# A change to a kernel

A Trainium2 kernel in raw Bass. Each change is traced through the code before it is run; then its result is given, and at the end why.

## The inputs

From the reference program:

~~~python
kernel_name = 'mk_hybrid_d1_jaxref_r8_0aa94e'
~~~

The reference program's inputs, by name, type and shape:

~~~text
L0_attn_a_x: float32 [4, 512, 256]
L0_attn_a_wq_down: float32 [192, 256]
L0_attn_a_wq_up: float32 [2048, 192]
L0_attn_a_wq_rope: float32 [1024, 192]
L0_attn_a_q_norm_w: float32 [192]
L0_attn_a_wkv_down: float32 [64, 256]
L0_attn_a_kv_norm_w: float32 [64]
L0_attn_a_wkv_up: float32 [4096, 64]
L0_attn_a_wk_rope: float32 [64, 256]
L0_attn_a_wo: float32 [256, 2048]
L0_attn_b_W_in: float32 [256, 256]
L0_attn_b_W_out: float32 [256, 256]
L0_attn_b_log_A: float32 [32, 8]
L0_attn_b_W_dt: float32 [32, 256]
L0_attn_b_b_dt: float32 [32]
L0_ffn_lut: float32 [16]
L0_ffn_gate_idx: int32 [688, 256]
L0_ffn_up_idx: int32 [688, 256]
L0_ffn_down_idx: int32 [256, 688]
~~~

## The kernel

This version passes the check below. Parts that the changes do not touch are left out, as marked.

~~~python
import concourse.bass as bass
from concourse import mybir
from contextlib import ExitStack
F32 = mybir.dt.float32
F32R = mybir.dt.float32r
BF16 = mybir.dt.bfloat16
I32 = mybir.dt.int32
ALU = mybir.AluOpType
ACT = mybir.ActivationFunctionType
P = 128
BATCH, SEQ, DIM = 4, 512, 256
TB = SEQ // P
CK = DIM // P
HEADS, NOPE, ROPE, DV = 16, 128, 64, 128
QR, KR = 192, 64
QB = QR - P
DOWN = QR + KR + ROPE
G = 4
UNITS = TB * (HEADS // G)
# ... lines 20 to 27 left out
SM_SCALE = float(NOPE + ROPE) ** -0.5
# ... lines 29 to 35 left out
def blocks_before(n):
    if n < 0:
        return blocks_before(UNITS + n) - blocks_before(UNITS)
    return sum(tile_of(m) + 1 for m in range(n))
def step_of(b, nb, step, n, *k):
    if 0 <= n < UNITS:
        step(b, n, *k)
    elif n >= UNITS and nb is not None:
        step(nb, n - UNITS, *k)
def free_after(e, sem, count):
    if not (isinstance(count, int) and count <= 0):
        e.wait_ge(sem, count)
# ... lines 48 to 58 left out
def build(nc, x_in, wq_down, wq_up, wq_rope, q_norm_w, wkv_down, kv_norm_w, wkv_up, wk_rope, wo,
# ... lines 60 to 62 left out
    with ctx:
# ... lines 64 to 77 left out
        cos2 = keep("cos2", [P, TB, ROPE], F32)
        sin2 = keep("sin2", [P, TB, ROPE], F32)
# ... lines 80 to 82 left out
        qn_a = keep("qn_a", [P, 1], F32)
        qn_b = keep("qn_b", [P, 1], F32)
        kvn = keep("kvn", [P, KR], F32)
# ... lines 86 to 107 left out
        wa_hi = r1("wa_hi", [P, HEADS, 2, KR], F32R)
        wa_lo = r1("wa_lo", [P, HEADS, 2, KR], F32R)
        wb_hi = r1("wb_hi", [P, HEADS, 2, KR], F32R)
        wb_lo = r1("wb_lo", [P, HEADS, 2, KR], F32R)
# ... lines 112 to 128 left out
        k_rot = r2("k_rot", [P, TB, ROPE], F32)
# ... lines 130 to 134 left out
        v_hl = r2("v_hl", [P, TB, 2, KR], F32R)
        prep_at = r2.at
        q_tok = r2("q_tok", [P, 2, G, P], F32)
        q_rot = r2("q_rot", [P, G, ROPE], F32)
# ... lines 139 to 143 left out
        pt_lo = r2("pt_lo", [P, 2, G, P], F32R)
        o_a = r2("o_a", [P, 2, G, P], F32R)
        o_b = r2("o_b", [P, 2, G, P], F32R)
        r2f = Arena(nc, r2_at, r2_size)
        silu = r2f("silu", [P, 2, SEQ], F32)
        h_f = r2f("h_f", [P, 2, SEQ], F32)
        xp_hi = r2f("xp_hi", [P, CK, SEQ], F32R)
        xp_lo = r2f("xp_lo", [P, CK, SEQ], F32R)
        sp = r2f("sp", [P, CK, SEQ], F32)
        dts = r2f("dts", [P, CK, SEQ], F32)
        decay = r2f("decay", [P, CK, SEQ], F32)
        ys = r2f("ys", [P, CK, SEQ], F32)
        y_hi = r2f("y_hi", [P, CK, SEQ], F32R)
        y_lo = r2f("y_lo", [P, CK, SEQ], F32R)
        ssm_nat = nc.alloc_sbuf_tensor_at("ssm_nat", [P, 3, CK, DIM], F32, offset=r2_at)
        r2p = Arena(nc, prep_at, late_at - prep_at)
        wqr = r2p("wqr", [P, HEADS // 2, QR + QB], F32)
        dn_nat = r2p("dn_nat", [P, 3, DIM], F32)
        wkn = r2p("wkn", [P, HEADS, KR], F32)
        wv2 = nc.alloc_sbuf_tensor_at("wv2", [P, HEADS, 2, KR], F32, offset=late_at - 4 * G * SEQ)
        wo_t = nc.alloc_sbuf_tensor_at("wo_t", [P, HEADS, DIM], F32, offset=late_at)
        GC = GT * DIM // 11
        hot = r2("hot", [P, GC], F32)
        GU_CHUNKS, DN_CHUNKS = GT * DIM // GC, -(-CK * INTER // GC)
        bank = [nc.alloc_psum_tensor(f"bank{i}", [P, 512], F32) for i in range(8)]
        def sem(name):
            return ctx.enter_context(nc.semaphore(name))
        x_in_s = [sem(f"x_in{b}") for b in range(BATCH)]
        const_in, bias_in, ident_in, tables_in = sem("const_in"), sem("bias_in"), sem("ident_in"), sem("tables_in")
        dnat_in, ssm_in, wkn_in, wv_in, wqr_in, wo_in = (
            sem(n) for n in ("dnat_in", "ssm_in", "wkn_in", "wv_in", "wqr_in", "wo_in"))
        wqu_in = [sem(f"wqu_in{k}") for k in range(2)]
        gu_in, dn_in = sem("gu_in"), sem("dn_in")
        consts = sem("consts")
# ... lines 178 to 183 stand in the diff
        ln_stats, ln_aggr, ln_ref, ln_norm = (
            sem(n) for n in ("ln_stats", "ln_aggr", "ln_ref", "ln_norm"))
        xt_mm, xt_hi_s, xt_lo_s = sem("xt_mm"), sem("xt_hi_s"), sem("xt_lo_s")
        dp_mm, dp_cp, sq, rms_ref, tok = (
            sem(n) for n in ("dp_mm", "dp_cp", "sq", "rms_ref", "tok"))
        at_mm, at_hi, at_lo = sem("at_mm"), sem("at_hi"), sem("at_lo")
        qa_mm, qa_cp, q_rope = sem("qa_mm"), sem("qa_cp"), sem("q_rope")
        qt_mm, qt_hi_s, qt_lo_s = sem("qt_mm"), sem("qt_hi_s"), sem("qt_lo_s")
        s_mm, s_max, s_exp = sem("s_mm"), sem("s_max"), sem("s_exp")
        recip_s, norm_a, norm_d = sem("recip_s"), sem("norm_a"), sem("norm_d")
        pt_mm, pt_hi_s, pt_lo_s, pv_mm = sem("pt_mm"), sem("pt_hi_s"), sem("pt_lo_s"), sem("pv_mm")
        o_hi_s, o_lo_s, y_mm = sem("o_hi_s"), sem("o_lo_s"), sem("y_mm")
        x_add = [sem(f"x_add{layer}") for layer in range(4)]
        class Ffn:
            def __init__(self, name):
                self.gu_mm, self.silu, self.hf, self.hhi, self.hlo, self.dn_mm = (
                    sem(name + n) for n in ("gu_mm", "silu", "hf", "hhi", "hlo", "dn_mm"))
        ffn = {1: Ffn("f1_"), 3: Ffn("f3_")}
        xp_mm, xp_hi_s, xp_lo_s, dt_mm = sem("xp_mm"), sem("xp_hi_s"), sem("xp_lo_s"), sem("dt_mm")
        sp_act, sp_relu, dt_sum, dec_s, scan_s = (
            sem(n) for n in ("sp_act", "sp_relu", "dt_sum", "dec_s", "scan_s"))
        y_hi_s, y_lo_s, so_mm = sem("y_hi_s"), sem("y_lo_s"), sem("so_mm")
        stored = sem("stored")
        block = ctx.enter_context(nc.Block())
        def t_down(c):
            def pe(e, o):
                for r, rows in ((0, P), (1, P), (2, ROPE)):
                    last = nc.tensor.transpose(o[:, r * P:r * P + rows], dn_nat[0:rows, r, c * P:(c + 1) * P],
                                               ident[0:rows, 0:rows])
                return last
            def act(e, o):
                return nc.scalar.copy(down_hi[:, c, :], o[:, 0:DOWN])
            def dve(e, o):
                return nc.vector.tensor_tensor(down_lo[:, c, :], o[:, 0:DOWN], down_hi[:, c, :], ALU.subtract)
            return pe, act, dve
        def split_scaled(o, hi, lo, s):
            def act(e, b):
                return nc.scalar.activation(hi, o(b), ACT.Copy, scale=s[:, 0:1])
            def dve(e, b):
                return nc.vector.scalar_tensor_tensor(out=lo, in0=o(b), scalar=s[:, 0:1],
                                                      in1=hi, op0=ALU.mult, op1=ALU.subtract)
            return act, dve
        def t_nope(part, k):
            hs = slice(8 * k, 8 * k + 8)
            hi, lo, s = ((wa_hi, wa_lo, qn_a), (wb_hi, wb_lo, qn_b))[part]
            def pe(e, o):
                for j in range(8):
                    last = nc.tensor.matmul(o[:, j * KR:(j + 1) * KR], wqu[:, 8 * k + j, part * P:(part + 1) * P],
# ... lines 232 to 235 left out
        def t_rope(part, k):
            hs = slice(8 * k, 8 * k + 8)
            hi, lo, s = ((wa_hi, wa_lo, qn_a), (wb_hi, wb_lo, qn_b))[part]
# ... lines 239 to 245 left out
        def t_wo_t(k):
# ... lines 247 to 252 left out
            def act(e, o):
                return nc.scalar.copy(wo_t[:, 2 * k, :], o[:, 0:DIM])
# ... lines 255 to 257 left out
        def t_ssm(j):
# ... lines 259 to 264 left out
            def act(e, o):
                return nc.scalar.copy(ssm_hi[:, j, :, :], o[:, :].rearrange("p (c n) -> p c n", c=CK))
# ... lines 267 to 270 left out
        def t_vo(k):
# ... lines 272 to 277 left out
            def act(e, o):
                nc.scalar.copy(wo_a[:, 2 * k:2 * k + 2, :], o[:, :].rearrange("p (h n) -> p h n", h=2))
                return nc.scalar.copy(wo_b[KR:P, 2 * k:2 * k + 2, :], o[KR:P, :].rearrange("p (h n) -> p h n", h=2))
            def dve(e, o):
                return nc.vector.tensor_tensor(wo_b[0:KR, 2 * k:2 * k + 2, :],
                                               o[0:KR, :].rearrange("p (h n) -> p h n", h=2),
                                               wo_a[0:KR, 2 * k:2 * k + 2, :], ALU.subtract)
            return pe, act, dve
        def t_gu(c, k):
# ... lines 287 to 294 left out
            def act(e, o):
                return nc.scalar.copy(gu_hi[:, c, c0:c1], o[:, 0:c1 - c0])
# ... lines 297 to 299 left out
        def t_dn(k):
# ... lines 301 to 309 left out
            def act(e, o):
                if not tail:
                    return nc.scalar.copy(dn_hi[:, 2 * k:2 * k + 2, :], o[:, :].rearrange("p (f n) -> p f n", f=2))
                nc.scalar.copy(dn_hi[:, 2 * k, :], o[:, 0:DIM])
                nc.scalar.copy(dn_hi[0:TAIL, FT, :], o[0:TAIL, DIM:2 * DIM])
                return nc.scalar.copy(dn_hi[UP0:UP0 + TAIL, FT, :], o[0:TAIL, DIM:2 * DIM])
# ... lines 316 to 343 left out
        def pe_tasks(e, k0, k1):
            for k in range(k0, k1):
# ... lines 346 to 352 left out
                free_after(e, prep_dve, bank_free(k))
# ... lines 354 to 370 left out
        def rsqrt_step(k, sem_, c0, v, r, t):
# ... lines 372 to 375 left out
            elif k == 1:
                last = e.tensor_scalar(r.bitcast(I32), t.bitcast(I32), -1.0, float(0x5F3759DF), ALU.mult, ALU.add)
            elif k % 3 == 2:
                last = e.tensor_tensor(t, r, r, ALU.mult)
            elif k % 3 == 0:
                last = e.scalar_tensor_tensor(out=t, in0=t, scalar=-0.5, in1=v, op0=ALU.mult, op1=ALU.mult)
            else:
                last = e.scalar_tensor_tensor(out=r, in0=t, scalar=1.5, in1=r, op0=ALU.add, op1=ALU.mult)
            last.then_inc(sem_, 1)
        LN_STEPS = TB + 1 + RSQRT + TB
        def ln_step(k, p, xb):
# ... lines 387 to 402 left out
            elif k < LN_STEPS:
# ... lines 404 to 406 left out
                e.tensor_scalar(xn[:, t, :], rows(t), mv[:, t, 0:1], ln_r[:, t:t + 1],
                                ALU.subtract, ALU.mult).then_inc(ln_norm, 1)
        def dve_ln(p, xb):
            for k in range(LN_STEPS):
                ln_step(k, p, xb)
        def xt_bank(p, c):
            return bank[(6 if isinstance(p, int) and p == 1 else 4) + c]
        def pe_xt(p):
            e = nc.tensor
            e.wait_ge(ln_norm, p * TB + TB)
            e.wait_ge(xt_lo_s, 2 * p)
            for c in range(CK):
                for t in range(TB):
                    last = nc.tensor.transpose(xt_bank(p, c)[:, t * P:(t + 1) * P], xn[:, t, c * P:(c + 1) * P],
                                               ident[:, :])
                last.then_inc(xt_mm, 1)
        def act_xt(p):
            for c in range(CK):
                nc.scalar.wait_ge(xt_mm, 2 * p + c + 1)
                nc.scalar.copy(xt_hi[:, c, :], xt_bank(p, c)[:, :]).then_inc(xt_hi_s, 1)
        def dve_xt(p):
            for c in range(CK):
                nc.vector.wait_ge(xt_hi_s, 2 * p + c + 1)
                nc.vector.tensor_tensor(xt_lo[:, c, :], xt_bank(p, c)[:, :], xt_hi[:, c, :], ALU.subtract)\
                    .then_inc(xt_lo_s, 1)
        def wait_xt(e, p):
            e.wait_ge(xt_hi_s, 2 * p + 2)
            e.wait_ge(xt_lo_s, 2 * p + 2)
        def split_mm(o, pairs, start, stop):
            n = len(pairs)
            for k, (l_hi, l_lo, r_hi, r_lo) in enumerate(pairs):
                nc.tensor.matmul(o, l_hi, r_hi, start=start and k == 0, stop=False)
                nc.tensor.matmul(o, l_hi, r_lo, start=False, stop=False)
                last = nc.tensor.matmul(o, l_lo, r_hi, start=False, stop=stop and k == n - 1)
            return last
        def dve_x_add(layer, b, t, o):
            xr = x[:, bass.ds(b * TB + t, 1), :].rearrange("p a d -> p (a d)")
# ... lines 444 to 449 stand in the diff
        primed = {
            "act": [qa_cp, s_exp, dec_s, y_hi_s, ffn[1].silu, ffn[3].silu],
            "dve": [tok, qt_lo_s, o_lo_s, dt_sum, scan_s, y_lo_s, sp_relu, ffn[1].hf, ffn[3].hf, *x_add],
            "pe": [at_mm, so_mm],
        }
        def prime(e, name):
            for s in primed[name]:
                e.sem_inc(s, 1)
        @block.sync
        def _(sp_):
            xr = x_in.rearrange("b (t p) d -> b p t d", p=P)
            outr = out.rearrange("b (t p) d -> b p t d", p=P)
            sp_.dma_start(ident[:, :], c_ident).then_inc(ident_in, 16)
            sp_.dma_start(x[:, 0:TB, :], xr[0]).then_inc(x_in_s[0], 16)
            sp_.dma_start(dn_nat[:, 0, :], wq_down[0:P, :]).then_inc(dnat_in, 16)
            sp_.dma_start(dn_nat[0:QB, 1, :], wq_down[P:QR, :]).then_inc(dnat_in, 16)
            sp_.dma_start(dn_nat[QB:QB + KR, 1, :], wkv_down[:, :]).then_inc(dnat_in, 16)
            wkr = wk_rope.rearrange("(r two) d -> two r d", two=2)
            for two in range(2):
                sp_.dma_start(dn_nat[32 * two:32 * two + 32, 2, :], wkr[two]).then_inc(dnat_in, 16)
            kvu = wkv_up.rearrange("(h two d) r -> two d h r", h=HEADS, two=2)
            sp_.dma_start(wkn[:, :, :], kvu[0]).then_inc(wkn_in, 16)
            qu = wq_up.rearrange("(h d) q -> d h q", h=HEADS)
            for k in range(2):
                sp_.dma_start(wqu[:, 8 * k:8 * k + 8, 0:QR], qu[:, 8 * k:8 * k + 8, :]).then_inc(wqu_in[k], 16)
            qrr = wq_rope.rearrange("(g hh r two) q -> hh two r g q", hh=2, two=2, r=ROPE // 2)
            for hh in range(2):
                for two in range(2):
                    rows = slice(64 * hh + 32 * two, 64 * hh + 32 * two + 32)
                    sp_.dma_start(wqr[rows, :, 0:QR], qrr[hh, two]).then_inc(wqr_in, 16)
            sp_.dma_start(cos2[:, :, :], c_cos).then_inc(tables_in, 16)
            sp_.dma_start(sin2[:, :, :], c_sin).then_inc(tables_in, 16)
            sp_.dma_start(mask[:, :], c_mask).then_inc(tables_in, 16)
            sp_.dma_start(wo_nat[:, :, :], wo.rearrange("(c p) d -> p c d", p=P)).then_inc(wo_in, 16)
# ... lines 484 to 502 left out
        def _(pool):
# ... lines 504 to 523 left out
            pool.wait_ge(const_in, 16 * 7)
# ... lines 525 to 530 left out
            for idx, w_flat in ((idx_gu[:, :, :].rearrange("p t d -> p (t d)"), w_gu[:, :, :].rearrange("p t d -> p (t d)")),
                                (idx_dn[:, :, :].rearrange("p c f -> p (c f)"), w_dn[:, :])):
                cols = idx.shape[1]
                for c in range(0, cols, GC):
                    n = min(GC, cols - c)
                    w = w_flat[:, c:c + n]
                    for v in range(LUT):
                        dst = hot[:, 0:n] if v else w
                        nc.gpsimd.tensor_scalar(dst, idx[:, c:c + n], float(v), lut[:, v:v + 1],
                                                ALU.is_equal, ALU.mult).then_inc(lut_hot, 1)
# ... lines 541 to 547 left out
        def _(act):
            prime(act, "act")
            act.dma_start(qn_a[:, :], q_norm_w[0:P].unsqueeze(1)).then_inc(const_in, 16)
            for k in range(2):
                act.dma_start(qn_b[k * QB:(k + 1) * QB, :], q_norm_w[P:QR].unsqueeze(1)).then_inc(const_in, 16)
            act.dma_start(kvn[:, :], kv_norm_w.unsqueeze(0).to_broadcast([P, KR])).then_inc(const_in, 16)
            act.dma_start(lut[:, :], lut_in.unsqueeze(0).to_broadcast([P, LUT])).then_inc(const_in, 16)
            for c in range(CK):
                act.dma_start(a_neg[:, c:c + 1], log_a.rearrange("h (e a) -> (h e) a", a=1)[c * P:(c + 1) * P, :])\
                    .then_inc(const_in, 16)
            act.wait_ge(consts, 1)
            nc.scalar.copy(warm[:, :], one[:, :])
            def down_copy(b, t):
                act.wait_ge(dp_mm, b * TB + t + 1)
                if t == 0:
                    act.wait_ge(at_mm, 1 + 3 * b)
                    act.wait_ge(tok, 1 + 14 * b)
                nc.scalar.copy(cd[:, t, :], bank[2 + t % 2][:, 0:DOWN]).then_inc(dp_cp, 1)
                act.wait_ge(dp_cp, b * TB + t + 1)
                for k, (c0, c1) in enumerate(((0, QR), (QR, QR + KR))):
                    nc.scalar.activation(bank[2 + t % 2][:, c0:c1], cd[:, t, c0:c1], ACT.Square,
                                         scale=float(c1 - c0) ** -0.5, accum_out=ms[:, 2 * t + k:2 * t + k + 1])\
                        .then_inc(sq, 1)
            def feature_high(b, k):
                dst, src, _, _ = feature_major[k]
                act.wait_ge(at_mm, 1 + 3 * b + k + 1)
                nc.scalar.copy(dst, src).then_inc(at_hi, 1)
            def exp(b, n, h):
                w = (tile_of(n) + 1) * P
                act.wait_ge(s_max, b * HEADS * TB + G * n + h + 1)
                if h == 0:
                    free_after(act, pt_mm, b * BLOCKS + blocks_before(n - 1))
                nc.scalar.activation(prob[:, n % 2, h, 0:w], bank[2 + h % 2][:, 0:w], ACT.Exp,
                                     bias=bias_m[:, n % 2, h:h + 1], scale=-1.0,
                                     accum_out=den[:, n % 2, h:h + 1]).then_inc(s_exp, 1)
# ... lines 583 to 590 stand in the diff
                nc.scalar.copy(qt_hi[:, n % 2, :, :].rearrange("p h d -> p (h d)"), bank[1][:, :])\
                    .then_inc(qt_hi_s, 1)
            def normalise(b, n, h):
                w = (tile_of(n) + 1) * P
                act.wait_ge(recip_s, 2 * (b * UNITS + n) + 1)
                nc.scalar.activation(prob[:, n % 2, h, 0:w], prob[:, n % 2, h, 0:w], ACT.Copy,
                                     scale=rden[:, n % 2, h:h + 1]).then_inc(norm_a, 1)
            def pt_high(b, n, j):
                if j > tile_of(n):
                    return
                c = blocks_before(n) + j
                act.wait_ge(pt_mm, b * BLOCKS + c + 1)
                free_after(act, pv_mm, b * BLOCKS + c - 1)
                nc.scalar.copy(pt_hi[:, c % 2, :, :].rearrange("p h d -> p (h d)"), bank[4 + c % 2][:, :])\
                    .then_inc(pt_hi_s, 1)
            def out_high(b, n):
                act.wait_ge(pv_mm, b * BLOCKS + blocks_before(n + 1))
                free_after(act, y_mm, b * UNITS + n - 1)
                nc.scalar.copy(o_a[:, n % 2, :, :].rearrange("p h d -> p (h d)"), bank[6][:, :])\
                    .then_inc(o_hi_s, 1)
                nc.scalar.copy(o_b[0:KR, n % 2, :, :].rearrange("p h d -> p (h d)"), bank[6][0:KR, :])\
                    .then_inc(o_hi_s, 1)
            def act_slot(s, b, nb):
                def do(step, n, *k):
                    step_of(b, nb, step, n, *k)
                do(normalise, s - 4, 1)
                do(exp, s - 3, 0)
                do(pt_high, s - 5, 3)
                do(qt_high, s - 2)
                do(exp, s - 3, 1)
                do(pt_high, s - 4, 0)
                do(out_high, s - 5)
                do(exp, s - 3, 2)
                do(pt_high, s - 4, 1)
                do(exp, s - 3, 3)
                if nb is not None and s in (8, 9):
                    down_copy(nb, 2 * (s - 8))
                    down_copy(nb, 2 * (s - 8) + 1)
                if nb is not None and s == 18:
                    feature_high(nb, 2)
                do(q_copy, s)
                if nb is not None and s == 10:
                    act_xt(nb + 1)
                if nb is not None and s == 15:
                    feature_high(nb, 0)
                    feature_high(nb, 1)
                do(normalise, s - 3, 0)
                do(pt_high, s - 4, 2)
            act_xt(0)
            act_tasks(act, D0, N0)
# ... lines 641 to 646 stand in the diff
            act_tasks(act, N0 + 1, W0)
            for k in range(3):
                feature_high(0, k)
            nc.scalar.activation(a_neg[:, :], a_neg[:, :], ACT.Exp).then_inc(a_exp, 1)
            for s in range(LEAD):
                act_slot(s, 0, None)
                act_tasks(act, *early_tasks(s))
                if s == 3:
                    act_xt(1)
            with act.Fori(0, BATCH - 1) as b:
                for s in range(LEAD, UNITS + LEAD):
                    act_slot(s, b, b + 1)
            for s in range(LEAD, UNITS + DEPTH):
                act_slot(s, BATCH - 1, None)
            act.wait_ge(pads, 5)
            act_tasks(act, S0, F1)
            def ffn_act(layer):
                f = ffn[layer]
                n_gu = 2 * FT + 1
                with act.Fori(0, BATCH) as b:
                    def gate(m):
                        act.wait_ge(f.gu_mm, b * n_gu + 2 * m + 1)
                        if m >= 2:
                            act.wait_ge(f.hf, 1 + b * (FT + 1) + m - 1)
                        if m < FT:
                            nc.scalar.activation(silu[:, m % 2, :], bank[m % 2][:, :], ACT.Silu).then_inc(f.silu, 1)
                        else:
                            nc.scalar.activation(silu[UP0:UP0 + TAIL, m % 2, :], bank[m % 2][0:TAIL, :], ACT.Silu)\
                                .then_inc(f.silu, 1)
                    def high(m):
                        act.wait_ge(f.hf, 1 + b * (FT + 1) + m + 1)
                        rows = P if m < FT else TAIL
                        nc.scalar.copy(h_hi[0:rows, m, :], h_f[0:rows, m % 2, :]).then_inc(f.hhi, 1)
                    gate(0)
# ... lines 681 to 693 left out
            def xp_high(b):
                for m in range(CK):
                    act.wait_ge(xp_mm, CK * b + m + 1)
                    nc.scalar.copy(xp_hi[:, m, :], xp_bank(b, m)[:, :]).then_inc(xp_hi_s, 1)
# ... lines 698 to 708 left out
            def y_high(b):
                for m in range(CK):
                    act.wait_ge(scan_s, 1 + CK * b + m + 1)
                    act.wait_ge(so_mm, 1 + TB * b)
                    nc.scalar.copy(y_hi[:, m, :], ys[:, m, :]).then_inc(y_hi_s, 1)
# ... lines 714 to 726 left out
        def _(dve):
# ... lines 728 to 733 left out
            half = ROPE // 2
            TOKEN_STEPS = 1 + RSQRT + 2 * TB + 4
            def token_step(k, b):
                kr = cd[:, :, QR + KR:DOWN]
# ... lines 738 to 744 left out
                elif n < TB:
                    dve.wait_ge(rms_ref, c0 + RSQRT)
                    nc.vector.tensor_scalar(cd[:, n, 0:QR], cd[:, n, 0:QR], rms_r[:, 2 * n:2 * n + 1], None, ALU.mult)\
                        .then_inc(tok, 1)
                elif n < 2 * TB:
                    t = n - TB
                    nc.vector.scalar_tensor_tensor(out=cd[:, t, QR:QR + KR], in0=cd[:, t, QR:QR + KR],
                                                   scalar=rms_r[:, 2 * t + 1:2 * t + 2], in1=kvn[:, :],
                                                   op0=ALU.mult, op1=ALU.mult).then_inc(tok, 1)
                elif n < 2 * TB + 2:
                    a = slice(0, half) if n == 2 * TB else slice(half, ROPE)
                    o = slice(half, ROPE) if n == 2 * TB else slice(0, half)
                    nc.vector.tensor_tensor(k_rot[:, :, a], kr[:, :, o], sin2[:, :, a], ALU.mult).then_inc(tok, 1)
                elif n == 2 * TB + 2:
                    dve.wait_ge(tok, 1 + 14 * b + 10)
                    nc.vector.tensor_tensor(kr, kr, cos2[:, :, :], ALU.mult).then_inc(tok, 1)
                elif n == 2 * TB + 3:
                    dve.wait_ge(tok, 1 + 14 * b + 11)
                    nc.vector.tensor_tensor(kr, kr, k_rot[:, :, :], ALU.add).then_inc(tok, 1)
            def split_values(b):
                kv = cd[:, :, QR:QR + KR]
                nc.vector.tensor_copy(v_hl[:, :, 0, :], kv).then_inc(tok, 1)
                dve.wait_ge(tok, 1 + 14 * b + 13)
                nc.vector.tensor_tensor(v_hl[:, :, 1, :], kv, v_hl[:, :, 0, :], ALU.subtract).then_inc(tok, 1)
            def feature_low(b, k):
                dst_hi, src, dst, hi = feature_major[k]
                dve.wait_ge(at_hi, 3 * b + k + 1)
                nc.vector.tensor_tensor(dst, src, hi, ALU.subtract).then_inc(at_lo, 1)
            def row_max(b, n, h):
                w = (tile_of(n) + 1) * P
                dve.wait_ge(s_mm, b * HEADS * TB + G * n + h + 1)
                free_after(dve, s_exp, 1 + b * HEADS * TB + G * (n - 2) + h + 1)
                settle(n % 2 * G + h)
                nc.vector.tensor_tensor_reduce(out=bank[2 + h % 2][:, 0:w], in0=bank[2 + h % 2][:, 0:w],
                                               in1=mask[:, TB * P - w:TB * P], scale=1.0, scalar=3e38,
                                               op0=ALU.add, op1=ALU.min,
# ... lines 781 to 797 stand in the diff
                dve.wait_ge(qt_hi_s, b * UNITS + n + 1)
                free_after(dve, s_mm, b * HEADS * TB + G * (n - 1))
                nc.vector.tensor_tensor(qt_lo[:, n % 2, :, :].rearrange("p h d -> p (h d)"), bank[1][:, :],
                                        qt_hi[:, n % 2, :, :].rearrange("p h d -> p (h d)"), ALU.subtract)\
                    .then_inc(qt_lo_s, 1)
            def recip(b, n, k):
                dve.wait_ge(s_exp, 1 + b * HEADS * TB + G * n + 2 * k + 2)
                free_after(dve, (norm_a, norm_d)[k], b * 2 * UNITS + 2 * (n - 1))
                nc.vector.reciprocal(rden[:, n % 2, 2 * k:2 * k + 2], den[:, n % 2, 2 * k:2 * k + 2])\
                    .then_inc(recip_s, 1)
            def normalise(b, n, h):
                w = (tile_of(n) + 1) * P
                dve.wait_ge(recip_s, 2 * (b * UNITS + n) + 2)
                nc.vector.tensor_scalar(prob[:, n % 2, h, 0:w], prob[:, n % 2, h, 0:w],
                                        rden[:, n % 2, h:h + 1], None, ALU.mult).then_inc(norm_d, 1)
            def pt_low(b, n, j):
                if j > tile_of(n):
                    return
                c = blocks_before(n) + j
                dve.wait_ge(pt_hi_s, b * BLOCKS + c + 1)
                free_after(dve, pv_mm, b * BLOCKS + c - 1)
                nc.vector.tensor_tensor(pt_lo[:, c % 2, :, :].rearrange("p h d -> p (h d)"), bank[4 + c % 2][:, :],
                                        pt_hi[:, c % 2, :, :].rearrange("p h d -> p (h d)"), ALU.subtract)\
                    .then_inc(pt_lo_s, 1)
            def out_low(b, n):
                dve.wait_ge(o_hi_s, 2 * (b * UNITS + n) + 2)
                nc.vector.tensor_tensor(o_b[KR:P, n % 2, :, :].rearrange("p h d -> p (h d)"), bank[6][0:KR, :],
                                        o_a[0:KR, n % 2, :, :].rearrange("p h d -> p (h d)"), ALU.subtract)\
                    .then_inc(o_lo_s, 1)
            def add_output(b, n):
                if n % (HEADS // G) == HEADS // G - 1:
                    dve.wait_ge(y_mm, b * UNITS + n + 1)
                    dve_x_add(0, b, tile_of(n), bank[7])
            def dve_slot(s, b, nb, early=(0, 0)):
                def do(step, n, *k):
                    step_of(b, nb, step, n, *k)
                def between(k):
                    if nb is None:
                        return
                    if s in (8, 9):
                        if s == 8 and k == 0:
                            dve.wait_ge(x_add[0], 1 + b * TB)
                        ln_step(GAPS * (s - 8) + k, nb + 1, (nb + 1) % BATCH)
                    if s in (10, 11):
                        token_step(GAPS * (s - 10) + k, nb)
                if s >= 2:
                    dve_tasks(dve, *early)
                do(recip, s - 3, 0)
                between(0)
                do(pt_low, s - 4, 1)
                between(1)
                do(add_output, s - 6)
                between(2)
                do(recip, s - 3, 1)
                between(3)
                if nb is not None and s == 18:
                    feature_low(nb, 2)
                do(row_max, s - 2, 0)
                between(4)
                do(normalise, s - 3, 2)
                between(5)
# ... lines 859 to 864 stand in the diff
                between(7)
                do(row_max, s - 2, 1)
                between(8)
                if nb is not None and s == 10:
# ... lines 869 to 875 stand in the diff
                do(qt_low, s - 1)
                between(11)
                do(row_max, s - 2, 2)
                between(12)
                do(pt_low, s - 3, 0)
                do(row_max, s - 2, 3)
# ... lines 882 to 888 stand in the diff
                token_step(k, 0)
            dve_tasks(dve, N0 + 2, W0)
            for k in range(3):
                feature_low(0, k)
            split_values(0)
            dve.wait_ge(a_exp, 1)
            nc.vector.tensor_scalar(a_neg[:, :], a_neg[:, :], -1.0, None, ALU.mult).then_inc(a_ready, 1)
            for s in range(LEAD):
                dve_slot(s, 0, None, early_tasks(s))
                if s == 1:
                    dve.wait_ge(x_in_s[1], 16)
                    dve_ln(1, 1)
                if s == 3:
                    dve_xt(1)
            for b in range(2, BATCH):
                dve.wait_ge(x_in_s[b], 16)
            with dve.Fori(0, BATCH - 1) as b:
                for s in range(LEAD, UNITS + LEAD):
                    dve_slot(s, b, b + 1)
            for s in range(LEAD, UNITS + DEPTH):
                dve_slot(s, BATCH - 1, None)
            dve.wait_ge(y_mm, BATCH * UNITS)
            nc.vector.memset(h_hi[32:64, FT, :].bitcast(F32), 0.0).then_inc(pads, 1)
            nc.vector.memset(dn_hi[32:64, FT, :].bitcast(F32), 0.0).then_inc(pads, 1)
            for r0 in (32, 64):
                nc.vector.memset(dn_lo[r0:min(2 * r0, UP0 + TAIL), FT, :].bitcast(F32), 0.0).then_inc(pads, 1)
            dve.wait_ge(pads, 5)
            dve_tasks(dve, S0, F1)
            def ffn_dve(layer):
                f = ffn[layer]
                n_gu = 2 * FT + 1
                dve.wait_ge(x_add[layer - 1], 1 + BATCH * TB)
                with dve.Fori(0, BATCH) as b:
                    dve.wait_ge(x_add[layer], 1 + b * TB)
# ... lines 923 to 925 left out
                    for m in range(FT + 1):
# ... lines 927 to 932 left out
                        if m < FT:
                            nc.vector.tensor_tensor(h_f[:, m % 2, :], bank[2 + m % 2][:, :], silu[:, m % 2, :],
                                                    ALU.mult).then_inc(f.hf, 1)
                        else:
                            nc.vector.tensor_tensor(h_f[0:TAIL, m % 2, :], bank[m % 2][UP0:UP0 + TAIL, :],
                                                    silu[UP0:UP0 + TAIL, m % 2, :], ALU.mult).then_inc(f.hf, 1)
# ... lines 939 to 965 left out
            def scan(b):
                dve.wait_ge(y_hi_s, 1 + CK * b)
                dve.wait_ge(y_lo_s, 1 + CK * b)
                for m in range(CK):
                    dve.wait_ge(dec_s, 1 + CK * b + m + 1)
                    nc.vector.tensor_tensor_scan(ys[:, m, :], decay[:, m, :], xp_bank(b, m)[:, :], 0.0,
                                                 ALU.mult, ALU.add).then_inc(scan_s, 1)
# ... lines 973 to 997 left out
                if b:
                    scan(b - 1)
                norm(b, TB + 6, LN_STEPS)
                if b < BATCH:
                    dt_relu(b)
                if b:
                    y_low(b - 1)
                if b < BATCH:
                    dve_xt(BATCH * 2 + b + 1)
                if b:
                    for t in range(TB):
                        dve.wait_ge(so_mm, 1 + TB * (b - 1) + t + 1)
                        dve_x_add(2, b - 1, t, xp_bank(b - 1, t % 2))
            ffn_dve(3)
        @block.tensor
        def _(pe):
            prime(pe, "pe")
            pe.wait_ge(ident_in, 16)
            pe_xt(0)
            pe_tasks(pe, D0, N0)
            def down(b, t):
                tt = slice(t * P, (t + 1) * P)
                split_mm(bank[2 + t % 2][:, 0:DOWN],
                         [(xt_hi[:, c, tt], xt_lo[:, c, tt], down_hi[:, c, :], down_lo[:, c, :])
                          for c in range(CK)], True, True).then_inc(dp_mm, 1)
            def to_features(b, k):
                _, o, _, _ = feature_major[k]
                c0, c1 = ((0, P), (P, QR), (QR, DOWN))[k]
                for t in range(TB):
                    last = nc.tensor.transpose(o[:, t * P:(t + 1) * P], cd[:, t, c0:c1], ident[:, :])
                last.then_inc(at_mm, 1)
            def q_up(b, n):
                tt = slice(tile_of(n) * P, (tile_of(n) + 1) * P)
                g = n % (HEADS // G)
# ... lines 1032 to 1037 stand in the diff
                o = bank[0][:, :]
                nc.tensor.matmul(o, qa_hi[:, tt], w(wa_hi), start=True, stop=False)
                nc.tensor.matmul(o, qa_hi[:, tt], w(wa_lo), start=False, stop=False)
                nc.tensor.matmul(o, qa_lo[:, tt], w(wa_hi), start=False, stop=False)
                nc.tensor.matmul(o, qb_hl[:, tt], w(wb_hi), start=False, stop=False)
# ... lines 1043 to 1048 stand in the diff
                last.then_inc(qt_mm, 1)
            def scores(b, n, h):
                w = (tile_of(n) + 1) * P
                if h == 0:
                    pe.wait_ge(qt_hi_s, b * UNITS + n + 1)
                    pe.wait_ge(qt_lo_s, 1 + b * UNITS + n + 1)
                if h == 0 and n == 0:
                    pe.wait_ge(at_hi, 3 * b + 3)
                    pe.wait_ge(at_lo, 3 * b + 3)
                free_after(pe, s_exp, 1 + b * HEADS * TB + G * n + h - 1)
                split_mm(bank[2 + h % 2][:, 0:w],
                         [(qt_hi[:, n % 2, h, :], qt_lo[:, n % 2, h, :], kt_hi[:, 0:w], kt_lo[:, 0:w])],
                         True, True).then_inc(s_mm, 1)
            def p_transpose(b, n, j):
                if j > tile_of(n):
                    return
                c = blocks_before(n) + j
                if j == 0:
                    pe.wait_ge(norm_a, b * 2 * UNITS + 2 * n + 2)
                    pe.wait_ge(norm_d, b * 2 * UNITS + 2 * n + 2)
                free_after(pe, pt_lo_s, b * BLOCKS + c - 1)
                for h in range(G):
                    last = nc.tensor.transpose(bank[4 + c % 2][:, h * P:(h + 1) * P],
                                               prob[:, n % 2, h, j * P:(j + 1) * P], ident[:, :])
                last.then_inc(pt_mm, 1)
            def values(b, n, j):
                if j > tile_of(n):
                    return
                c = blocks_before(n) + j
                if j == 0:
                    pe.wait_ge(o_lo_s, 1 + b * UNITS + n)
                if j == 0 and n == 0:
                    pe.wait_ge(tok, 1 + 14 * b + 14)
                v = v_hl[:, j, :, :].rearrange("p a r -> p (a r)")
# ... lines 1083 to 1088 left out
            def project(b, n):
                g = n % (HEADS // G)
                pe.wait_ge(o_hi_s, 2 * (b * UNITS + n) + 2)
                pe.wait_ge(o_lo_s, 1 + b * UNITS + n + 1)
# ... lines 1093 to 1100 left out
            def pe_slot(s, b, nb):
                def do(step, n, *k):
                    step_of(b, nb, step, n, *k)
                do(values, s - 5, 0)
                do(p_transpose, s - 5, 3)
                if nb is not None and s in (9, 10):
                    pe.wait_ge(sq, 2 * nb * TB + 4 * (s - 8))
                do(scores, s - 3, 1)
                do(values, s - 5, 1)
                if nb is not None and s == 16:
                    pe.wait_ge(at_lo, 3 * nb + 2)
                do(q_transpose, s - 2)
                if nb is not None and s == 11:
                    pe.wait_ge(xt_lo_s, 2 * nb + 4)
                do(p_transpose, s - 4, 0)
                do(values, s - 5, 2)
                do(scores, s - 3, 2)
                do(values, s - 5, 3)
                do(q_up, s)
                do(scores, s - 3, 3)
                do(p_transpose, s - 4, 1)
                do(project, s - 6)
                do(p_transpose, s - 4, 2)
                if nb is not None and s in (8, 9):
                    wait_xt(pe, nb)
                    for k in range(2):
                        pe.wait_ge(s_exp, 1 + b * HEADS * TB + G * (s - 2) + k - 1)
                        down(nb, 2 * (s - 8) + k)
                    pe.wait_ge(sq, 2 * nb * TB + 4 * (s - 8) + 2)
                if nb is not None and s == 18:
                    pe.wait_ge(s_exp, 1 + b * HEADS * TB + G * UNITS - 1)
                    to_features(nb, 2)
                do(scores, s - 2, 0)
                if nb is not None and s == 10:
                    pe.wait_ge(pt_lo_s, b * BLOCKS + blocks_before(s - 3))
                    pe_xt(nb + 1)
                if nb is not None and s == 15:
# ... lines 1138 to 1143 stand in the diff
            pe.wait_ge(prep_act, N0)
            pe.wait_ge(prep_dve, N0)
            down(0, 0)
            down(0, 1)
            pe_tasks(pe, N0, N0 + 1)
            for t in (2, 3):
                pe.wait_ge(sq, 2 * (t - 1))
                down(0, t)
            pe_tasks(pe, N0 + 1, W0)
            pe.wait_ge(prep_act, W0)
            pe.wait_ge(prep_dve, W0)
            pe.wait_ge(sq, 2 * TB)
            pe.wait_ge(tok, 1 + 12)
            for k in range(3):
                to_features(0, k)
            for s in range(LEAD):
                if s == 5:
                    wait_xt(pe, 1)
                if s == 6:
                    pe.wait_ge(prep_act, S0)
                    pe.wait_ge(prep_dve, S0)
                pe_slot(s, 0, None)
                pe_tasks(pe, *early_tasks(s))
                if s == 3:
                    pe.wait_ge(prep_dve, S0)
                    pe_xt(1)
            with pe.Fori(0, BATCH - 1) as b:
                for s in range(LEAD, UNITS + LEAD):
                    pe_slot(s, b, b + 1)
            for s in range(LEAD, UNITS + DEPTH):
                pe_slot(s, BATCH - 1, None)
            pe.wait_ge(x_add[0], 1 + BATCH * TB)
            pe_tasks(pe, S0, F1)
            pe.wait_ge(prep_act, F1)
# ... lines 1178 to 1256 left out
def _constants(np):
# ... lines 1258 to 1260 left out
    inv = (1.0 / np.float32(10000.0) ** (np.arange(0, ROPE, 2, dtype=np.float32) / np.float32(ROPE))).astype(np.float32)
    ang = np.outer(np.arange(SEQ, dtype=np.float32), inv).astype(np.float32)
    c, s = np.cos(ang), np.sin(ang)
    cos2 = np.concatenate([c, c], 1).reshape(TB, P, ROPE).transpose(1, 0, 2)
    sin2 = np.concatenate([-s, s], 1).reshape(TB, P, ROPE).transpose(1, 0, 2)
# ... lines 1266 to 1282 left out
~~~

## The check

Each version is built for the chip and then run in the instruction-level simulator with its race detector on. The run must end, and the outputs must be finite and agree with the reference within bounds. A version can fail by a data race, a semaphore race, a deadlock, NaN or inf, wrong values, a read of memory that it has not written, or a refusal by the build. The simulator fills memory that was never written with NaN and refuses most reads of bytes that still belong to an earlier tile.

## Change 1, to the kernel above

~~~diff
--- before.py
+++ after.py
@@ -178,6 +178,7 @@
         pads = sem("pads")
         a_exp, a_ready = sem("a_exp"), sem("a_ready")
         idx_ready = sem("idx_ready")
+        qn_ready = sem("qn_ready")
         qu_dup, qr_dup, v_dup = sem("qu_dup"), sem("qr_dup"), sem("v_dup")
         lut_hot, lut_sum = sem("lut_hot"), sem("lut_sum")
         prep_mm, prep_act, prep_dve = sem("prep_mm"), sem("prep_act"), sem("prep_dve")
@@ -444,6 +445,8 @@
             nc.vector.tensor_tensor(xr, o[:, 0:DIM], xr, ALU.add).then_inc(x_add[layer], 1)
         def xp_bank(b, m):
             return bank[6 * (b % 2) + m]
+        def heads(o):
+            return o[:, :].rearrange("p (h d) -> p h d", h=G)
         feature_major = ((qa_hi[:, :], bank[0][:, :], qa_lo[:, :], qa_hi[:, :]),
                          (qb_hl[0:QB, :], bank[1][0:QB, :], qb_hl[QB:P, :], qb_hl[0:QB, :]),
                          (kt_hi[:, :], bank[2][:, :], kt_lo[:, :], kt_hi[:, :]))
@@ -583,8 +586,7 @@
             def q_copy(b, n):
                 act.wait_ge(qa_mm, b * UNITS + n + 1)
                 free_after(act, qt_mm, b * UNITS + n - 1)
-                nc.scalar.mul(q_tok[:, n % 2, :, :].rearrange("p h d -> p (h d)"), bank[0][:, :], -SM_SCALE)\
-                    .then_inc(qa_cp, 1)
+                nc.scalar.copy(q_tok[:, n % 2, :, 0:KR], heads(bank[0])[:, :, 0:KR]).then_inc(qa_cp, 1)
             def qt_high(b, n):
                 act.wait_ge(qt_mm, b * UNITS + n + 1)
                 free_after(act, s_mm, b * HEADS * TB + G * (n - 1))
@@ -641,6 +643,9 @@
             down_copy(0, 0)
             down_copy(0, 1)
             act.wait_ge(const_in, 16 * 7)
+            for qn in (qn_a, qn_b):
+                nc.scalar.mul(qn[:, :], qn[:, :], -SM_SCALE).then_inc(qn_ready, 1)
+            act.wait_ge(qn_ready, 2)
             act_tasks(act, N0, N0 + 1)
             down_copy(0, 2)
             down_copy(0, 3)
@@ -781,17 +786,17 @@
                                                accum_out=bias_m[:, n % 2, h:h + 1]).then_inc(s_max, 1)
             def rope_q(b, n):
                 i = tile_of(n)
-                q = q_tok[:, n % 2, :, ROPE:2 * ROPE]
+                q, raw = q_tok[:, n % 2, :, KR:P], heads(bank[0])[:, :, KR:P]
                 cs = cos2[:, i:i + 1, :].to_broadcast([P, G, ROPE])
                 s0 = sin2[:, i:i + 1, 0:half].to_broadcast([P, G, half])
                 s1 = sin2[:, i:i + 1, half:ROPE].to_broadcast([P, G, half])
                 k = b * 4 * UNITS + 4 * n
-                dve.wait_ge(qa_cp, 1 + b * UNITS + n + 1)
+                dve.wait_ge(qa_mm, b * UNITS + n + 1)
+                free_after(dve, qt_mm, b * UNITS + n - 1)
+                nc.vector.tensor_tensor(q, raw, cs, ALU.mult).then_inc(q_rope, 1)
                 free_after(dve, q_rope, k)
-                nc.vector.tensor_tensor(q_rot[:, :, 0:half], q[:, :, half:ROPE], s0, ALU.mult).then_inc(q_rope, 1)
-                nc.vector.tensor_tensor(q_rot[:, :, half:ROPE], q[:, :, 0:half], s1, ALU.mult).then_inc(q_rope, 1)
-                dve.wait_ge(q_rope, k + 2)
-                nc.vector.tensor_tensor(q, q, cs, ALU.mult).then_inc(q_rope, 1)
+                nc.vector.tensor_tensor(q_rot[:, :, 0:half], raw[:, :, half:ROPE], s0, ALU.mult).then_inc(q_rope, 1)
+                nc.vector.tensor_tensor(q_rot[:, :, half:ROPE], raw[:, :, 0:half], s1, ALU.mult).then_inc(q_rope, 1)
                 dve.wait_ge(q_rope, k + 3)
                 nc.vector.tensor_tensor(q, q, q_rot[:, :, :], ALU.add).then_inc(q_rope, 1)
             def qt_low(b, n):
@@ -859,6 +864,7 @@
                 do(normalise, s - 3, 3)
                 between(6)
                 if nb is not None and s == 15:
+                    do(rope_q, s)
                     feature_low(nb, 0)
                     feature_low(nb, 1)
                 do(pt_low, s - 4, 2)
@@ -869,7 +875,8 @@
                     dve_xt(nb + 1)
                 do(pt_low, s - 4, 3)
                 between(9)
-                do(rope_q, s)
+                if nb is None or s != 15:
+                    do(rope_q, s)
                 if s < 2:
                     dve_tasks(dve, *early)
                 between(10)
@@ -882,7 +889,7 @@
                 do(out_low, s - 4)
                 if nb is not None and s == 19:
                     split_values(nb)
-            dve.wait_ge(const_in, 16 * 7)
+            dve.wait_ge(qn_ready, 2)
             dve_tasks(dve, N0, N0 + 2)
             dve.wait_ge(tables_in, 16 * 3)
             for k in range(TOKEN_STEPS):
@@ -1032,6 +1039,7 @@
                 def w(m):
                     return m[:, g * G:(g + 1) * G, :, :].rearrange("p h a r -> p (h a r)")
                 pe.wait_ge(qa_cp, 1 + b * UNITS + n)
+                free_after(pe, q_rope, 4 * (b * UNITS + n) - 1)
                 if n == 0:
                     pe.wait_ge(at_hi, 3 * b + 2)
                     pe.wait_ge(at_lo, 3 * b + 2)
@@ -1043,6 +1051,7 @@
                 nc.tensor.matmul(o, qb_hl[:, tt], w(wb_lo), start=False, stop=True).then_inc(qa_mm, 1)
             def q_transpose(b, n):
                 pe.wait_ge(q_rope, 4 * (b * UNITS + n + 1))
+                pe.wait_ge(qa_cp, 1 + b * UNITS + n + 1)
                 pe.wait_ge(qt_lo_s, 1 + b * UNITS + n)
                 for h in range(G):
                     last = nc.tensor.transpose(bank[1][:, h * P:(h + 1) * P], q_tok[:, n % 2, h, :], ident[:, :])
@@ -1138,6 +1147,7 @@
                     pe.wait_ge(tok, 1 + 14 * nb + 12)
                     pe.wait_ge(qt_lo_s, 1 + b * UNITS + UNITS - 2)
                     pe.wait_ge(qa_cp, 1 + b * UNITS + UNITS)
+                    pe.wait_ge(q_rope, 4 * (b * UNITS + UNITS) - 1)
                     to_features(nb, 0)
                     to_features(nb, 1)
             wait_xt(pe, 0)
~~~

### Trace

1. Hunks in order.
   - New semaphore `qn_ready`.
   - New helper `heads(o)`, a [P, G, 128] view of a bank.
   - ACT `q_copy` copies only columns 0:KR of each head of `bank[0]` to `q_tok`, unscaled.
   - ACT multiplies `qn_a` and `qn_b` by -SM_SCALE, incrementing `qn_ready` twice.
   - DVE `rope_q` reads columns KR:P of `bank[0]` directly, waits on `qa_mm` and `qt_mm`, and its multiply by cosine moves first.
   - In `dve_slot`, `rope_q` at s == 15 moves ahead of `feature_low` when nb is set.
   - DVE start waits `qn_ready` 2.
   - PE `q_up` gains a wait on `q_rope`; `q_transpose` gains `qa_cp`; the s == 15 block gains `q_rope`.

2. Is the scale still applied once? `split_scaled` multiplies by `s[:, 0:1]`, and both `t_nope` and `t_rope` choose `qn_a` or `qn_b`. All parts of wa and wb thus carry -SM_SCALE. The projection and rotary step are linear, so `q_tok` holds the former values up to rounding. The old `mul` is gone, so there is no double scale.

3. Who writes and reads `qn_a` and `qn_b`? The DMAs into `const_in` are 1 + 2 + 1 + 1 + 2 = 7, so `act.wait_ge(const_in, 16 * 7)` covers the loads. The two muls increment `qn_ready`; ACT waits for 2 before tasks from N0, and DVE waits for 2 before its own. The latter also implies const_in 112, so `kvn` stays covered. Whether the omitted Pool lines read `qn_a` cannot be seen.

4. Operand shapes. KR = 64 and P = 128, so `q` and `raw` are [128, 4, 64], as is the broadcast `cs`. Each half is [128, 4, 32]. Each DVE instruction has one PSUM input and one SBUF input, all fp32 and aligned. This is legal, since the second-PSUM-input rule is not touched.

5. `q_rope` counts. With k = 4N for global unit N, the cosine product makes k+1, the two `q_rot` writes make k+2 and k+3, and the add makes k+4.
   - Before `q_rot` is overwritten, the wait for k covers the previous add.
   - The add waits k+3, covering all three inputs.
   - `q_transpose` waits 4(N+1).
   
   All increments come from DVE, a FIFO engine, so no other producer can meet them.

6. Reuse of `q_tok`. At unit n the slot is n % 2 and its former reader is `q_transpose(n-2)`. `free_after(dve, qt_mm, b*UNITS + n - 1)` means that transpose completed. For units 0 and 1 of the first batch there is no earlier reader of `q_tok`. ACT has the same wait. ACT writes 0:64 and DVE writes 64:128, so the writes are disjoint. The transpose needs both, and waits `q_rope` 4(N+1) and `qa_cp` 1+N+1, with one primed.

7. Reuse of `bank[0]` by PE. `q_up(n)` waits `qa_cp` 1+N (ACT finished N-1) and `q_rope` 4N-1 = 4(N-1)+3 (all three DVE reads finished). First trip: -1, skipped. N = 1: 3. N = 16: 63. At s == 15 `to_features(nb, 0)` writes `bank[0]` after `qa_cp` 1+16(b+1) and `q_rope` 64(b+1)-1. PE overwrites are closed against both readers.

8. Does the new PE wait close a cycle? In slot s, `q_up(s)` needs `rope_q(s-1)` in DVE slot s-1. Before that DVE reaches `row_max(s-3, 1)`, which needs `scores(s-3, 1)`, early in PE slot s. It also reaches `pt_low(s-5, 3)`, needing `p_transpose(s-5, 3)`, second in PE slot s. Both precede `q_up(s)`. `row_max(s-3, 2)` lies after `rope_q(s-1)` and its scores also precede `q_up`. No cycle.

9. Slot 15 in the loop. PE waits q_rope 63 before `to_features`, and `feature_low(nb, 0)` needs those features. With `rope_q` after it there would be a cycle; `do(rope_q, s)` now comes first. It needs `q_up(15)` and `q_transpose(13)`, both earlier in PE slot 15. `row_max(13, 0)` before it needs `scores(13, 0)`, which stands before the PE block. The condition `if nb is None or s != 15` keeps exactly one call. Slot 10 also works: PE slot 11 already waits `xt_lo_s` before `q_up(11)`.

10. What orders the two readers of `bank[0]`?
    `act.wait_ge(qa_mm, b * UNITS + n + 1)`, then the copy from `heads(bank[0])[:, :, 0:KR]`.
    DVE: `dve.wait_ge(qa_mm, b * UNITS + n + 1)`, then three reads of `raw`.
    The other waits are both `qt_mm` N-1. The removed line `dve.wait_ge(qa_cp, 1 + b * UNITS + n + 1)` was the only order between ACT's copy and DVE's rotary work, and DVE did not read PSUM then. For unit 0 each needs `qa_mm` 1. ACT may start its copy of 4×64 columns in all 128 partitions while DVE reads the other 4×64 columns. The columns are disjoint, but bank and quadrants are the same.

11. Does that count as a conflict? The Trainium skill's "PSUM — Partial Sum Buffer" page says two different engines in one bank and quadrant at once raise PSUM_COLLISION, ScalarE read with VectorE read included, even at disjoint columns, and that reads return wrong data. The guard must be by bank and quadrant. No direct wait in either direction exists: `q_copy` has no `q_rope` wait, and `rope_q` has none on `qa_cp`. `free_after(dve, q_rope, k)` concerns only DVE itself.

12. Do other printed readers share a bank unordered? `dve_xt` waits `xt_hi_s`, `qt_low` waits `qt_hi_s`, `pt_low` waits `pt_hi_s`, and `out_low` waits `o_hi_s` 2(N+1), both ACT copies, though its data needs only the first. So the printed ACT/DVE pairs are serialized; the `bank[0]` pair is the exception. The softplus lines are left out.

13. Weighing. Scale, counts, buffer reuse and slot order hold. The remaining fault is the unordered ACT and DVE reading of `bank[0]`, open already in unit 0. The doubt is whether the race detector treats two reads as a bank conflict; if it does not, the version should pass. The forecast is a PSUM bank conflict.

Verdict before the run: it fails with a data race (chance of passing: 36 in 100).

### Result

The version failed with a data race.

~~~text
PsumBankConflict: PSUM bank conflict (core 0): Activation READ(bank0) and the earlier DVE READ(bank0) both use PSUM bank 0, partitions 0-31, and nothing orders them: the earlier instruction is DVE instruction #71 and engine Activation is only synchronized with DVE instructions through #64.
Prior Instruction I-3259 : DVE TensorTensor out=[dt.float32@q_rot_111_set+32:[[256, 128], [64, 4], [1, 32]]] in=[dt.float32@bank0_set+64:[[512, 128], [128, 4], [1, 32]], dt.float32@sin2_61_set+32:[[256, 128], [0, 4], [1, 32]]] op=AluOpType.mult  update:S[q_rope]++1
Current Instruction I-1389 : ACT TensorCopy wait:S[qa_mm]>=1 out=[dt.float32@q_tok_110_set:[[1024, 128], [128, 4], [1, 64]]] in=[dt.float32@bank0_set:[[512, 128], [128, 4], [1, 64]]]  update:S[qa_cp]++1
~~~

## Trying a fix

Steps 10 and 11 found it: DVE #71, the second `q_rot` product, and ACT's `qa_mm` >= 1 copy read `bank0` unordered. Waiting on `qa_cp` in `rope_q` supplies the order; the reverse wait would hold ACT behind all three reads.

~~~diff
--- before.py
+++ after.py
@@ -792,5 +792,5 @@
                 s1 = sin2[:, i:i + 1, half:ROPE].to_broadcast([P, G, half])
                 k = b * 4 * UNITS + 4 * n
-                dve.wait_ge(qa_mm, b * UNITS + n + 1)
+                dve.wait_ge(qa_cp, 1 + b * UNITS + n + 1)
                 free_after(dve, qt_mm, b * UNITS + n - 1)
                 nc.vector.tensor_tensor(q, raw, cs, ALU.mult).then_inc(q_rope, 1)
~~~

With one primed count, `qa_cp` 1+N+1 means ACT's copy of unit N is done, and that copy waited `qa_mm`. ACT's next copy follows `q_up(N+1)`, which waits for the three DVE reads. The risk is a cycle at slot 15, where `rope_q` stands early; but `q_copy(15)` precedes ACT's `feature_high` and needs no later DVE work. A second fault in left-out lines or a tolerance remains possible, yet a pass is likely. Chance of passing: 87 in 100.

The patched version passed the check.

The pass confirms in the simulator that waiting on `qa_cp` orders the two `bank[0]` readers and that the early slot 15 closes no cycle; it was not run on a chip. It cures the fault. It gives up the overlap of `q_copy` with `rope_q` within a unit and keeps the direct PSUM reads. The reverse wait, in `q_copy` on `q_rope`, would do more than hold ACT behind the three reads. In slot 10 of the loop DVE's `dve_xt(nb + 1)` stands before `rope_q` and waits for ACT's `act_xt(nb + 1)`, which stands after `q_copy`, so by the printed order that wait would close a cycle; no run tried it.

## Why change 1 failed

The deciding rule comes from the message and from the Trainium skill's PSUM page: two engines may not use one bank and quadrant at once, reads against reads and disjoint columns included. By that page a chip whose reads overlap raises PSUM_COLLISION and mostly returns wrong data. Before the change DVE read `q_tok`, the SBUF copy, so only ACT read the bank at this stage.

The trace in hindsight. Steps 10 and 11 decided it. Step 4 is false in one clause: only the three DVE instructions that read `raw` have one PSUM and one SBUF input, while the final add reads `q` and `q_rot`, both in SBUF. Its conclusion stands, since no instruction there has two PSUM inputs. Step 2 rests partly on left-out lines of `t_nope` and `t_rope`, and step 12 covers printed pairs only. The result settles the doubt of step 13: the detector does count a read against a read. The pass of the patched version supports, in the simulator, steps 2 to 9 on scale, counts and the absence of a cycle, that clause of step 4 apart.

To carry over. When a change makes a second engine read a PSUM bank directly instead of an SBUF copy, check that some chain of waits orders the two readers wherever they share a 32-partition quadrant; a wait by both on the same matmul does not order them against each other, and disjoint columns do not help.
